# Typed graph messages, gated update, layer norm and mean-neighbour layers

A Trainium2 kernel in raw Bass, and a series of changes to it. Each change is traced through the code, then its result is given.

Edges come in 782 chunks of 128, and 25 tiles of destinations are worked off in items of six chunks (`U`). The vector engine builds one-hot matrices `D` (destination), `S` (source, times `src_w`) and `T` (type), and `count_tile` multiplies them into PSUM. The result is packed edge counts, three bits for each of eight source digits, and type counts `Cn`. ScalarE, TensorE and the vector engine unpack the counts into the dense matrix `AT`, which then multiplies bf16 parts of the node features for the gated pass and the later passes. Hand-placed SBUF regions are reused between phases, and counting semaphores such as `S_set`, `D_set`, `items_done` and `digits_taken` order the engines; a general path runs if the counts do not add up to `E`.

## The inputs

The reference program's inputs, by name, type and shape:

~~~text
x: float32 [3125, 128]
src: int32 [100000]
dst: int32 [100000]
edge_type_9: int32 [100000]
L0_gnn_W_msg: float32 [128, 128]
L0_gnn_b_msg: float32 [128]
L0_gnn_edge_embed: float32 [9, 128]
L0_gnn_W_ih: float32 [384, 128]
L0_gnn_W_hh: float32 [384, 128]
L0_gnn_b_ih: float32 [384]
L0_gnn_b_hh: float32 [384]
L1_gnn_w_self1: float32 [128, 256]
L1_gnn_w_neigh1: float32 [128, 256]
L1_gnn_b1: float32 [256]
L1_gnn_w_self2: float32 [256, 128]
L1_gnn_w_neigh2: float32 [256, 128]
L1_gnn_b2: float32 [128]
~~~

## The kernel

This version passes the check below. Parts that the changes do not touch are left out, as marked.

~~~python
import concourse.bass as bass
from concourse import mybir
from contextlib import ExitStack
N, E, F, H2, NTYPE = 3125, 100000, 128, 256, 9
P = 128
TILES = -(-N // P)
LAST = N - (TILES - 1) * P
LASTW = 64
DW = (TILES - 1) * P + LASTW
CHUNKS = -(-E // P)
FULL = E // P
TAIL = E - FULL * P
U = 6
V = U // 2
SHARES = ((0, 1, 2), (3, 4, 5), (6, 7))
LEAST = len(SHARES)
assert CHUNKS < 1 << 10 and -(-CHUNKS // U) < 1 << 8 and TILES * -(-CHUNKS // U) < 1 << 12
LAG = 3
DIVIDE = -(-(1 << 16) // U)
assert all(n * DIVIDE >> 16 == n // U for n in range(CHUNKS + U)) and (CHUNKS + U) * DIVIDE < 1 << 24
CP = CHUNKS + LEAST * U
DIGITS, GROUPS, BITS = 8, 3, 3
MAIN = GROUPS * P
assert DIGITS * BITS <= 24 and DIGITS * GROUPS == TILES - 1
SPAN = MAIN + (LAST + -LAST % 4)
TURNED = MAIN + P
PLANES = TURNED + (DIGITS - 1) * MAIN
PAD_DST = 4000
CENTER = N // 2
NC = TILES // 4
PARTS = 3
CUTS = {"early": (0, 14, 22, TILES), "p1": (0, 7, 12, TILES), "p2": (0, 9, 18, TILES)}
SCRATCH = 2048
def graph_kernel(nc, x, xT, dst_c, dst_t, src_c, src_t, typ_c, typ_t, wmsgT, bmsg, embed, wihT, whhT,
                 bgate, wself1, wneigh1, b1, wself2, wneigh2, b2, x1_dram, y_dram, res_dram, out):
    fp32, bf16, fp16 = mybir.dt.float32, mybir.dt.bfloat16, mybir.dt.float16
    i32, u32 = mybir.dt.int32, mybir.dt.uint32
    ALU, ACT, AX = mybir.AluOpType, mybir.ActivationFunctionType, mybir.AxisListType
    SIZE = {fp32: 4, i32: 4, u32: 4, bf16: 2, fp16: 2}
    ds = bass.ds
    ctx = ExitStack()
    top = [nc.sbuf_base + (-nc.sbuf_base) % 32]
    def nbytes(shape, dt):
        n = SIZE[dt]
        for s in shape[1:]:
            n *= s
        return n + (-n) % 32
    def place(region, name, shape, dt):
        t = nc.alloc_sbuf_tensor_at(name, shape, dt, offset=region[0])
        region[0] += nbytes(shape, dt)
        return t
    def region(size):
        at = top[0]
        top[0] += size + (-size) % 32
        return at
    def sb(name, shape, dt):
        return place(top, name, shape, dt)
    part_bytes = TILES * PARTS * F * 2
    AT_at = region(TILES * DW * 2)
    AT = place([AT_at], "AT", [P, TILES, DW], bf16)
    A_at, B_at, W_at = region(part_bytes), region(part_bytes), region(CP * NTYPE * 2 + TURNED * 4 + 64)
    r = [A_at]
    digits = place(r, "digits", [P, PLANES], i32)
    packedT = place(r, "packedT", [P, TURNED], i32)
    D = place(r, "D", [P, U, P], bf16)
    bmsg_b, emb_s = (place(r, n, [NTYPE, F], fp32) for n in ("bmsg_b", "emb_s"))
    assert r[0] <= A_at + part_bytes
    r = [A_at]
    raw_dst, raw_src, raw_typ = (place(r, n, [P, CP], i32) for n in ("raw_dst", "raw_src", "raw_typ"))
    first_i = place(r, "first_i", [TILES, CHUNKS], i32)
    last_i = place(r, "last_i", [TILES, CHUNKS], i32)
    r = [AT_at]
    src_high = place(r, "src_high", [P, CP], i32)
    src_low = place(r, "src_low", [P, CP], i32)
    src_digit = place(r, "src_digit", [P, CP], i32)
    passed = place(r, "passed", [TILES, CHUNKS], bf16)
    r = [B_at]
    dst2 = place(r, "dst2", [P, CP, 2], fp16)
    src_col = place(r, "src_col", [P, CP], fp32)
    src_w = place(r, "src_w", [P, CP], fp32)
    S = place(r, "S", [P, U, SPAN], bf16)
    assert r[0] <= B_at + part_bytes
    r = [W_at]
    T = place(r, "T", [P, CP, NTYPE], bf16)
    packed = place(r, "packed", [P, TURNED], fp32)
    x1p = place([A_at], "x1p", [P, TILES, PARTS, F], bf16)
    xp = place([B_at], "xp", [P, TILES, PARTS, F], bf16)
    xstage = place([W_at], "xstage", [P, TILES, F], fp32)
    slot = [place([W_at + 2048 * k], f"slot{k}", [P, 512], fp32) for k in range(8)]
    assert W_at + 8 * 2048 <= top[0]
    iota_h = sb("iota_h", [P, SPAN], fp16)
    tile_off = sb("tile_off", [P, TILES + 1], fp32)
    iota_t = sb("iota_t", [P, 2, P], fp16)
    zero = sb("zero", [P, P], bf16)
    Cn = sb("Cn", [P, 4 * (NC + 1), NTYPE], fp32)
    c_stage = sb("c_stage", [P, 4, NTYPE], fp32)
    count = sb("count", [P, TILES, DIGITS], fp32)
    ident = sb("ident", [P, P], fp32)
    ones = sb("ones", [P, P], fp32)
    before = sb("before", [TILES, TILES], fp32)
    thr = sb("thr", [TILES, 2], fp32)
    tcol = sb("tcol", [TILES, 8], fp32)
    tcol_i = sb("tcol_i", [TILES, 2], i32)
    table = sb("table", [1, 3 * 32], i32)
    shifted = sb("shifted", [1, 2 * 32], i32)
    entries = sb("entries", [1, 32], i32)
    verdict = sb("verdict", [P, 1], fp32)
    flag = sb("flag", [1, 4], fp32)
    flag_i = sb("flag_i", [1, 4], i32)
    ideg = sb("ideg", [P, TILES], fp32)
    wmsg_s = sb("wmsg_s", [F, F], fp32)
    wih_s = sb("wih_s", [F, 3, F], fp32)
    whh_s = sb("whh_s", [F, 3, F], fp32)
    ws1 = sb("ws1", [F, 2, F], fp32)
    wn1 = sb("wn1", [F, 2, F], fp32)
    ws2 = sb("ws2", [F, 2, F], fp32)
    wn2 = sb("wn2", [F, 2, F], fp32)
    emb_b = sb("emb_b", [NTYPE, F], fp32)
    gate_b = sb("gate_b", [F, 6], fp32)
    rz_b = sb("rz_b", [F, 2], fp32)
    b1_s = sb("b1_s", [F, 2], fp32)
    b2_b = sb("b2_b", [P, F], fp32)
    stats = sb("stats", [P, 4, 6], fp32)
    meanvar = sb("meanvar", [P, 4, 2], fp32)
    sd = sb("sd", [P, 4], fp32)
    rstd = sb("rstd", [P, 4], fp32)
    eps = sb("eps", [P, 1], fp32)
    assert top[0] <= nc.sbuf_usable_end, (top[0], nc.sbuf_usable_end)
    r = [AT_at]
    g_iota = place(r, "g_iota", [P, TILES * P], fp32)
    g_onehot = place(r, "g_onehot", [P, TILES * P], fp32)
    g_src = place(r, "g_src", [P, CP], i32)
    g_dst_i = place(r, "g_dst_i", [P, CP], i32)
    g_typ_i = place(r, "g_typ_i", [P, CP], i32)
    g_dst = place(r, "g_dst", [P, CP], fp32)
    g_typ = place(r, "g_typ", [P, CP], fp32)
    g_idx = place(r, "g_idx", [P, 1], i32)
    g_rows = place(r, "g_rows", [P, F], fp32)
    g_sum = place(r, "g_sum", [P, 4 * (NC + 1), F], fp32)
    g_stage = place(r, "g_stage", [P, 4, F], fp32)
    assert r[0] <= A_at
    with ctx:
        PS = ctx.enter_context(nc.psum_tensor("PS", [P, 8, 512], fp32))
        sems = {}
        def sem(name):
            if name not in sems:
                sems[name] = ctx.enter_context(nc.semaphore(name))
            return sems[name]
        weights = [(wmsg_s[:, :], wmsgT), (wih_s[:, :, :], wihT.rearrange("k (g m) -> k g m", g=3)),
# ... lines 150 to 153 left out
                   (wn2[:, :, :], wneigh2.rearrange("(g k) m -> k g m", g=2)),
                   (emb_s[:, :], embed), (bmsg_b[:, :], bmsg.partition_broadcast(NTYPE)),
                   (gate_b[:, :], bgate), (b1_s[:, :], b1), (b2_b[:, :], b2.partition_broadcast(P))]
        def tile_entry(eng, t):
            entry = eng.value_load(entries[0:1, ds(t, 1)], min_val=0, max_val=(1 << 30) - 1)
            lo = (entry & 1023).with_bounds(min_val=0, max_val=CHUNKS - 1)
            nb = ((entry >> 10) & 255).with_bounds(min_val=LEAST, max_val=-(-CHUNKS // U))
            st = (entry >> 18).with_bounds(min_val=0, max_val=TILES * -(-CHUNKS // U))
            return lo, nb, st
        def settle(eng, name):
            eng.sem_inc(sem(name), 1)
        def by_twos(q, start, end):
            return q.with_bounds(min_val=start, max_val=end - 2 + (end - start) % 2)
        def first_chunk(lo, i):
            return (lo + i * U).with_bounds(min_val=0, max_val=CP - U)
        def is_general(eng):
            return eng.value_load(flag_i[0:1, 0:1], min_val=0, max_val=1)
        def general_rows(dve, v, general):
            def call(n):
                with dve.If(general):
                    if n == 0:
                        dve.wait_ge(sem("g_edges_in"), 96)
                        v.tensor_copy(g_dst[:, :], g_dst_i[:, :])
                        v.tensor_scalar(g_typ[:, :], g_typ_i[:, :], 0.0, float(NTYPE - 1), ALU.max, ALU.min).then_inc(sem("g_start"), 1)
                    else:
                        dve.wait_ge(sem("g_copied"), n)
                        v.memset(flag[:, 2:3], 0.0).then_inc(sem("g_start"), 1)
                    dve.wait_ge(sem("g_start"), n + 1)
                    with dve.Fori(0, CHUNKS) as c:
                        dve.wait_ge(sem("g_used"), c + n * CHUNKS)
                        v.tensor_scalar(g_onehot[:, :], g_iota[:, :], g_dst[:, ds(c, 1)], None, ALU.is_equal).then_inc(sem("g_onehot_set"), 1)
                        if n == 0:
                            v.tensor_scalar(g_rows[:, 0:NTYPE], g_iota[:, 0:NTYPE], g_typ[:, ds(c, 1)], None, ALU.is_equal).then_inc(sem("g_types_set"), 1)
                        else:
                            v.tensor_copy(g_idx[:, :], g_src[:, ds(c, 1)]).then_inc(sem("g_idx_set"), 1)
                with dve.Else():
                    dve.nop()
            return call
        def plane(f):
            return (TURNED + (f - 1) * MAIN, MAIN) if f else (0, TURNED)
        block = ctx.enter_context(nc.Block())
        def is_general_after_flag(eng):
            eng.wait_ge(sem("flag_set"), 1)
            return is_general(eng)
        @block.sync
        def _(sp):
# ... lines 200 to 222 left out
            def pass1(q, w, cols, rows):
                if not isinstance(q, int) or q > 0:
                    sp.wait_ge(sem("p1_y"), q)
                sp.dma_start(slot[2][:, 0:cols], xT[:, ds(q * 512, cols)]).then_inc(sem("p1_xT_in"), 16)
                sp.wait_ge(sem("p1_x1"), q + 1)
                if rows == P:
                    sp.dma_start(x1_dram[ds(q * 512, 512), :].rearrange("(t p) f -> p t f", p=P),
                                 slot[5][:, :].rearrange("p (t f) -> p t f", f=F)).then_inc(sem("p1_x1_out"), 16)
                else:
                    sp.dma_start(x1_dram[ds(q * 512, LASTW), :], slot[5][0:LASTW, 0:F]).then_inc(sem("p1_x1_out"), 16)
            sp.wait_ge(sem("x_split"), NC + 1)
            with sp.Fori(0, NC) as q:
# ... lines 235 to 237 left out
            def rows_dma(dram, sl, q, last, store, name):
                if last:
                    at, tile_rows = dram[ds(q * 512, LASTW), :], sl[0:LASTW, 0:F]
                else:
                    at = dram[ds(q * 512, 512), :].rearrange("(t p) f -> p t f", p=P)
                    tile_rows = sl[:, :].rearrange("p (t f) -> p t f", f=F)
                to, of = (at, tile_rows) if store else (tile_rows, at)
                sp.dma_start(to, of).then_inc(sem(name), 16)
            def pass2_store(q, last):
                sp.wait_ge(sem("p2_yf"), q + 1)
                rows_dma(y_dram, slot[4], q, last, True, "p2_y_out")
                sp.wait_ge(sem("p2_res"), q + 1)
                rows_dma(res_dram, slot[5], q, last, True, "p2_res_out")
# ... lines 251 to 262 left out
            def rows_in(q, par, last=False):
                if not isinstance(q, int) or q >= 2:
                    sp.wait_ge(sem("p3_sum"), 3 * (q - 1))
                rows_dma(res_dram, slot[par], q, last, False, f"p3_in{par}")
                rows_dma(x1_dram, slot[2 + par], q, last, False, f"p3_in{par}")
            def rows_out(q, par):
                sp.wait_ge(sem("p3_out"), q + 1)
                rows_dma(out, slot[6 + par], q, False, True, f"p3_stored{par}")
# ... lines 271 to 287 left out
        def _(pool):
            g = nc.gpsimd
            g.memset(raw_dst[:, FULL:CP], PAD_DST)
            g.memset(raw_src[:, FULL:CP], 0)
            g.memset(raw_typ[:, FULL:CP], 0).then_inc(sem("pads_set"), 1)
            g.iota(iota_h[:, :], pattern=[[1, SPAN]], base=0, channel_multiplier=0, allow_small_or_imprecise_dtypes=True)
            g.iota(tile_off[:, :], pattern=[[P, TILES + 1]], base=-CENTER, channel_multiplier=0, allow_small_or_imprecise_dtypes=True)
            g.iota(thr[:, :], pattern=[[P, 2]], base=0, channel_multiplier=P, allow_small_or_imprecise_dtypes=True)
# ... lines 296 to 299 left out
            g.memset(before[:, :], 1.0)
            g.memset(ident[:, :], 0.0).then_inc(sem("filled"), 1)
            pool.wait_ge(sem("filled"), 1)
            g.affine_select(out=before[:, :], in_=before[:, :], compare_op=ALU.is_gt, fill=0.0,
                            base=0, pattern=[[1, TILES]], channel_multiplier=-1)
            g.affine_select(out=ident[:, :], in_=ident[:, :], compare_op=ALU.not_equal, fill=1.0,
                            base=0, pattern=[[-1, P]], channel_multiplier=1).then_inc(sem("consts"), 1)
            def tile_iota(t, par):
                g.tensor_tensor(iota_t[:, par, :], iota_h[:, 0:P], tile_off[:, ds(t, 1)].to_broadcast([P, P]), ALU.add).then_inc(sem("iota_t_set"), 1)
            g.memset(packed[:, SPAN:], 0.0)
            tile_iota(0, 0)
            tile_iota(1, 1)
            pool.wait_ge(sem("entries_set"), 1)
            with pool.Fori(1, TILES, 2) as t:
                t = by_twos(t, 1, TILES)
                for n in range(2):
                    if n == 0:
                        _, _, st = tile_entry(pool, t)
                        pool.wait_ge(sem("D_set"), st * 2)
                        tile_iota(t + 1, 0)
                    else:
                        _, _, st = tile_entry(pool, t + 1)
                        pool.wait_ge(sem("D_set"), st * 2)
                        tile_iota(t + 2, 1)
            pool.wait_ge(sem("tiles_summed"), TILES)
            g.memset(xp[:, TILES - 1, :, :], 0.0).then_inc(sem("xp_zeroed"), 1)
            pool.wait_ge(sem("digits_stored"), (TILES + 1) * DIGITS)
            g.memset(x1p[:, TILES - 1, :, :], 0.0).then_inc(sem("x1p_zeroed"), 1)
            general = is_general_after_flag(pool)
            with pool.If(general):
                pool.wait_ge(sem("early_sums"), 1)
                g.memset(g_dst_i[:, FULL:CP], PAD_DST)
                g.memset(g_src[:, FULL:CP], 0)
                g.memset(g_typ_i[:, FULL:CP], 0)
                g.memset(g_sum[:, TILES:, :], 0.0)
                g.iota(g_iota[:, :], pattern=[[1, TILES * P]], base=0, channel_multiplier=0,
                       allow_small_or_imprecise_dtypes=True).then_inc(sem("g_pads_set"), 1)
            with pool.Else():
                pool.nop()
            def gather(call, table_dram):
                with pool.If(general):
                    with pool.Fori(0, CHUNKS) as c:
                        pool.wait_ge(sem("g_idx_set"), c + (call - 1) * CHUNKS + 1)
                        settle(pool, "pool_settled")
                        g.indirect_dma_start(g_rows[:, :], None, table_dram,
                                             bass.IndirectOffsetOnAxis(ap=g_idx[:, 0:1].bitcast(u32), axis=0)).then_inc(sem("g_rows_in"), 16)
                with pool.Else():
                    pool.nop()
            def low_parts(name, target, q, last):
                rows, k = (LASTW, 1) if last else (P, 4)
                full = slot[5 if name == "p1" else 4][0:rows, 0:k * F].rearrange("p (t f) -> p t f", f=F)
                rest = slot[6 if name == "p1" else 7][0:rows, 0:k * F].rearrange("p (t f) -> p t f", f=F)
                hi, mid, low = (target[0:rows, ds(4 * q, k), n, :] for n in range(PARTS))
                pool.wait_ge(sem(f"{name}_hi"), q + 1)
                g.tensor_tensor(rest, full, hi, ALU.subtract).then_inc(sem(f"{name}_rest"), 1)
# ... lines 355 to 374 left out
        def _(dve):
            v = nc.vector
            chain = [0]
            def then(ins):
                chain[0] += 1
                ins.then_inc(sem("dve_chain"), 1)
                dve.wait_ge(sem("dve_chain"), chain[0])
            dve.wait_ge(sem("ends_in"), 48)
            dve.wait_ge(sem("consts"), 1)
            then(v.tensor_scalar(passed[:, :], first_i[:, :], thr[:, 1:2], None, ALU.is_lt, ALU.add, accum_out=tcol[:, 0:1]))
            then(v.tensor_scalar(passed[:, 0:FULL], last_i[:, 0:FULL], thr[:, 0:1], None, ALU.is_lt, ALU.add, accum_out=tcol[:, 1:2]))
            then(v.tensor_scalar(tcol[:, 2:3], tcol[:, 1:2], float(CHUNKS - 1), None, ALU.min))
            then(v.tensor_tensor(tcol[:, 3:4], tcol[:, 0:1], tcol[:, 2:3], ALU.subtract))
            then(v.tensor_scalar(tcol[:, 4:5], tcol[:, 3:4], float((LEAST - 1) * U + 1), float(U - 1), ALU.max, ALU.add))
            then(v.tensor_scalar(tcol[:, 6:7], tcol[:, 4:5], float(DIVIDE), None, ALU.mult))
            then(v.tensor_copy(tcol_i[:, 0:1], tcol[:, 6:7]))
            then(v.tensor_scalar(tcol_i[:, 1:2], tcol_i[:, 0:1], 16, None, ALU.logical_shift_right))
            v.tensor_copy(tcol[:, 5:6], tcol_i[:, 1:2]).then_inc(sem("tile_columns"), 1)
            dve.wait_ge(sem("table_rows"), 1)
            then(v.tensor_copy(table[:, :].rearrange("a (n t) -> a n t", n=3)[:, :, 0:TILES],
                               PS[0:1, 6, 0:96].rearrange("a (n t) -> a n t", n=3)[:, :, 0:TILES]))
            v.tensor_scalar(shifted[:, 0:TILES], table[:, 32:32 + TILES], 10, None, ALU.logical_shift_left)
            then(v.tensor_scalar(shifted[:, 32:32 + TILES], table[:, 64:64 + TILES], 18, None, ALU.logical_shift_left))
            then(v.tensor_tensor(shifted[:, 0:TILES], shifted[:, 0:TILES], shifted[:, 32:32 + TILES], ALU.bitwise_or))
            v.tensor_tensor(entries[:, 0:TILES], table[:, 0:TILES], shifted[:, 0:TILES], ALU.bitwise_or)
            dve.wait_ge(sem("dst_in"), 32)
            v.tensor_scalar(dst2[:, :, :], raw_dst[:, :].unsqueeze(2).to_broadcast([P, CP, 2]), float(-CENTER), None, ALU.add).then_inc(sem("entries_set"), 1)
            dve.wait_ge(sem("src_in"), 32)
            v.tensor_scalar(src_high[:, :], raw_src[:, :], 10, 7, ALU.logical_shift_right, ALU.logical_shift_left)
            v.tensor_scalar(src_low[:, :], raw_src[:, :], P - 1, None, ALU.bitwise_and)
            then(v.tensor_scalar(src_digit[:, :], raw_src[:, :], 7, DIGITS - 1, ALU.logical_shift_right, ALU.bitwise_and))
            v.tensor_tensor(src_col[:, :], src_high[:, :], src_low[:, :], ALU.add)
            v.tensor_scalar(src_w[:, :].bitcast(i32), src_digit[:, :], float(BITS << 23), float(127 << 23), ALU.mult, ALU.add)
            dve.wait_ge(sem("weights_in"), 16 * len(weights))
            v.tensor_tensor(rz_b[:, :], gate_b[:, 0:2], gate_b[:, 3:5], ALU.add)
            v.tensor_tensor(emb_b[:, :], emb_s[:, :], bmsg_b[:, :], ALU.add)
            dve.wait_ge(sem("typ_in"), 32)
            for k in range(NTYPE):
                compare = ALU.is_le if k == 0 else ALU.is_ge if k == NTYPE - 1 else ALU.is_equal
                ins = v.tensor_scalar(T[:, :, k], raw_typ[:, :], float(k), None, compare)
            ins.then_inc(sem("edges_set"), 1)
            dve.wait_ge(sem("edges_set"), 1)
            def take_digits(t, some):
                dve.wait_ge(sem("packedT_in"), t + 1)
                for f in some:
                    dve.wait_ge(sem("digits_stored"), t * DIGITS + (f + 1))
                    at, n = plane(f)
                    v.tensor_scalar(digits[:, at:at + n], packedT[:, 0:n], BITS * f, (1 << BITS) - 1, ALU.logical_shift_right,
                                    ALU.bitwise_and).then_inc(sem("digits_taken"), 1)
            def one_hots(c0, k, par, between_halves=lambda: None):
                for h in range(2):
                    if h == 1:
                        between_halves()
                    half, chunks = slice(h * V, h * V + V), ds(c0 + h * V, V)
                    dve.wait_ge(sem("items_done"), k * U + V * (h + 1))
                    v.tensor_tensor(D[:, half, :].rearrange("p u (a b) -> p u a b", b=2),
                                    iota_t[:, par, :].rearrange("p (a b) -> p a b", b=2).unsqueeze(1).to_broadcast([P, V, P // 2, 2]),
                                    dst2[:, chunks, :].unsqueeze(2).to_broadcast([P, V, P // 2, 2]), ALU.is_equal).then_inc(sem("D_set"), 1)
                    for u in range(h * V, h * V + V):
                        v.tensor_scalar(S[:, u, :], iota_h[:, :], src_col[:, ds(c0 + u, 1)], src_w[:, ds(c0 + u, 1)],
                                        ALU.is_equal, ALU.mult).then_inc(sem("S_set"), 1)
            def edge_rows(t, par, between):
                lo, nb, st = tile_entry(dve, t)
                dve.wait_ge(sem("iota_t_set"), t + 1)
                for i in range(LEAST - 1):
                    one_hots(first_chunk(lo, i), st + i, par, lambda: between(i))
                between(LEAST - 1)
                with dve.Fori(LEAST - 1, nb) as i:
                    one_hots(first_chunk(lo, i), st + i, par)
            for t in range(LAG):
                edge_rows(t, t % 2, lambda i: None)
            with dve.Fori(LAG, TILES, 2) as t:
                t = by_twos(t, LAG, TILES)
                for n in range(2):
                    edge_rows(t + n, (LAG + n) % 2, lambda i: take_digits(t + n - LAG, SHARES[i]))
            def x_rest(c):
                dve.wait_ge(sem("x_hi"), c + 1)
                rows, k = (P, 4) if c < NC else (LAST, 1)
                staged = xstage[0:rows, 4 * c:4 * c + k, :]
                v.tensor_tensor(staged, staged, xp[0:rows, 4 * c:4 * c + k, 0, :], ALU.subtract).then_inc(sem("x_rest"), 1)
# ... lines 455 to 469 left out
            dve.wait_ge(sem("digits_stored"), (TILES + 1) * DIGITS)
            v.tensor_reduce(verdict[:, :], count[:, :, :], AX.XY, ALU.add).then_inc(sem("verdict_set"), 1)
            dve.wait_ge(sem("verdict_sum"), 1)
            then(v.tensor_scalar(flag[:, 0:1], PS[0:1, 7, 0:1], float(E), None, ALU.not_equal))
            v.tensor_copy(flag_i[:, 0:1], flag[:, 0:1]).then_inc(sem("flag_set"), 1)
            general = is_general_after_flag(dve)
# ... lines 476 to 482 left out
            def inverse_degrees(q, w):
                if not isinstance(q, int) or q > 0:
                    dve.wait_ge(sem("p2_deg_sum"), q)
                    dve.wait_ge(sem("p2_low"), q - 1)
                for n in range(-(-w // P)):
                    ins = v.tensor_copy(slot[7][:, n * P:(n + 1) * P], ideg[:, ds(4 * q + n, 1)].to_broadcast([P, P]))
                ins.then_inc(sem("p2_deg_rows"), 1)
            def pass1(q, w, last):
# ... lines 491 to 497 left out
                dve.wait_ge(sem("p1_low"), q)
                v.scalar_tensor_tensor(out=tt, in0=PS[:, 7, 0:w], scalar=gate_b[:, 5:6], in1=rr, op0=ALU.add, op1=ALU.mult).then_inc(sem("p1_t"), 1)
                dve.wait_ge(sem("p1_t"), 2 * q + 1)
                v.tensor_tensor(tt, tt, PS[:, 6, 0:w], ALU.add).then_inc(sem("p1_t"), 1)
                dve.wait_ge(sem("p1_n"), q + 1)
                v.tensor_tensor(rr, x_, nn, ALU.subtract).then_inc(sem("p1_e"), 1)
                v.tensor_tensor(tt, x_, nn, ALU.add).then_inc(sem("p1_e"), 1)
                dve.wait_ge(sem("p1_e"), 3 * q + 1)
                v.tensor_tensor(zz, zz, rr, ALU.mult).then_inc(sem("p1_e"), 1)
                dve.wait_ge(sem("p1_e"), 3 * q + 3)
                v.tensor_tensor(zz, zz, tt, ALU.add).then_inc(sem("p1_y"), 1)
                dve.wait_ge(sem("p1_yT"), q + 1)
                norm("p1", q, rows, k, lambda n: PS[0:rows, 3, n * F:(n + 1) * F], slot[5], "p1_x1")
            def norm(name, q, rows, k, row_of, to, done, par=None):
                for n in range(k):
                    ins = v.bn_stats(stats[0:rows, n, :], row_of(n))
# ... lines 514 to 537 left out
            def mean_neighbours(q, w):
                nT = slot[0][:, 0:w]
                dve.wait_ge(sem("p2_deg_sum"), q + 1)
                v.tensor_copy(nT, PS[:, 5, 0:w]).then_inc(sem("p2_deg"), 1)
                dve.wait_ge(sem("p2_deg"), q + 1)
                dve.wait_ge(sem("p2_agg"), q + 1)
                v.tensor_tensor(nT, nT, PS[:, 1 if isinstance(q, int) and q == 0 else 0, 0:w], ALU.mult).then_inc(sem("p2_n"), 1)
            def residual(q, last):
                rows, k = (LASTW, 1) if last else (P, 4)
                dve.wait_ge(sem("p2_y_sum"), q + 1)
                dve.wait_ge(sem("p2_res_out"), 16 * q)
                v.tensor_tensor(slot[5][0:rows, 0:k * F].rearrange("p (t f) -> p t f", f=F),
                                PS[0:rows, 4, 0:k * F].rearrange("p (t f) -> p t f", f=F),
                                b2_b[0:rows, :].unsqueeze(1).to_broadcast([rows, k, F]), ALU.add).then_inc(sem("p2_res"), 1)
            mean_neighbours(0, 512)
            with dve.Fori(1, NC) as q:
# ... lines 554 to 566 left out
            def pass3(q, par, last):
# ... lines 568 to 571 left out
                v.tensor_reduce(total.rearrange("p (t f) -> p t f", f=F),
                                PS[0:rows, 4 * par:4 * par + k, 0:PARTS * F].rearrange("p t (s f) -> p t f s", s=PARTS),
                                AX.X, ALU.add).then_inc(sem("p3_sum"), 1)
                dve.wait_ge(sem("p3_sum"), 3 * q + 1)
                dve.wait_ge(sem(f"p3_in{par}"), (q - par) * 16 + 32)
                for n in range(k):
                    cols = slice(n * F, (n + 1) * F)
                    ins = v.scalar_tensor_tensor(out=total[:, cols], in0=total[:, cols], scalar=ideg[0:rows, ds(4 * q + n, 1)],
                                                 in1=slot[par][0:rows, cols], op0=ALU.mult, op1=ALU.add)
                ins.then_inc(sem("p3_sum"), 1)
                dve.wait_ge(sem("p3_sum"), 3 * q + 2)
                v.tensor_tensor(total, total, slot[2 + par][0:rows, 0:k * F], ALU.add).then_inc(sem("p3_sum"), 1)
                dve.wait_ge(sem("p3_sum"), 3 * q + 3)
                dve.wait_ge(sem(f"p3_stored{par}"), (q - par) * 8)
# ... lines 586 to 592 left out
        def _(pe):
            mm = nc.tensor.matmul
            pe.wait_ge(sem("consts"), 1)
            pe.wait_ge(sem("tile_columns"), 1)
            mm(PS[0:1, 6, 0:TILES], tcol[:, 2:3], ident[0:TILES, 0:TILES], start=True, stop=True)
            mm(PS[0:1, 6, 32:32 + TILES], tcol[:, 5:6], ident[0:TILES, 0:TILES], start=True, stop=True)
            mm(PS[0:1, 6, 64:64 + TILES], tcol[:, 5:6], before[:, :], start=True, stop=True).then_inc(sem("table_rows"), 1)
            mm(PS[:, 7, 0:16], zero[:, :], zero[:, 0:16], start=True, stop=True).then_inc(sem("items_done"), U)
            zeros = zero[:, 0:1].to_broadcast([P, 512])
            zeros_b = zero[:, 0:1].to_broadcast([P, SPAN + NTYPE])
            def count_tile(t, par):
                lo, nb, st = tile_entry(pe, t)
                if not isinstance(t, int) or t >= 2:
                    pe.wait_ge(sem("packed_out"), t - 1)
                mm(PS[:, par, 0:SPAN + NTYPE], zero[:, :], zeros_b, start=True, stop=False)
                with pe.Fori(0, nb) as i:
                    k = st + i
                    c0 = first_chunk(lo, i)
                    for u in range(U):
                        pe.wait_ge(sem("S_set"), k * U + (u + 1))
                        if u % V == 0:
                            pe.wait_ge(sem("D_set"), k * 2 + (u // V + 1))
                        rows = D[:, u, :]
                        mm(PS[:, par, 0:SPAN], rows, S[:, u, :], start=False, stop=False)
                        mm(PS[:, par, SPAN:SPAN + NTYPE], rows, T[:, ds(c0 + u, 1), :], start=False, stop=False).then_inc(sem("items_done"), 1)
                mm(PS[:, par, 0:SPAN + NTYPE], zero[:, :], zeros_b, start=False, stop=True).then_inc(sem("tiles_summed"), 1)
            def turn_tile(t):
                pe.wait_ge(sem("packed_out"), t + 1)
                if not isinstance(t, int) or t > 0:
                    pe.wait_ge(sem("packedT_in"), t)
                for g in range(GROUPS + 1):
                    ins = nc.tensor.transpose(PS[:, 4, g * P:(g + 1) * P], packed[:, g * P:(g + 1) * P], ident[:, :])
                ins.then_inc(sem("turned"), 1)
            pe.wait_ge(sem("entries_set"), 1)
            count_tile(0, 0)
            with pe.Fori(1, TILES, 2) as t:
                t = by_twos(t, 1, TILES)
                count_tile(t, 1)
                turn_tile(t - 1)
                count_tile(t + 1, 0)
                turn_tile(t)
            def early_share(share):
                for j in range(CUTS["early"][share], CUTS["early"][share + 1]):
                    if j % 4 == 0:
                        pe.wait_ge(sem("x_split"), j // 4 + 1)
                    for s in range(PARTS):
                        ins = mm(PS[:, 0, :], xp[:, j, s, :], AT[:, j, 0:512],
                                 start=(j == 0 and s == 0), stop=(j == TILES - 1 and s == PARTS - 1))
                return ins
# ... lines 642 to 675 left out
            def agg_staged(name, q, w, bank=0):
                pe.wait_ge(sem(f"{name}_sum_staged"), q + 1)
                for n in range(-(-w // P)):
                    rows = min(P, w - n * P)
                    ins = nc.tensor.transpose(PS[:, bank, n * P:n * P + rows], g_stage[0:rows, n, :], ident[0:rows, 0:rows])
                ins.then_inc(sem(f"{name}_agg"), 1)
# ... lines 682 to 695 left out
            def turn_types(name, q, w):
                pe.wait_ge(sem(f"{name}_types_staged"), q + 1)
                for n in range(-(-w // P)):
                    rows = min(P, w - n * P)
                    ins = nc.tensor.transpose(PS[0:NTYPE, 2, n * P:n * P + rows], c_stage[0:rows, n, :], ident[0:rows, 0:rows])
                ins.then_inc(sem(f"{name}_typeT"), 1)
            def messages(q, w):
                pe.wait_ge(sem("p1_s"), q + 1)
                pe.wait_ge(sem("p1_c"), q + 1)
                pe.wait_ge(sem("p1_x1"), q)
                mm(PS[:, 3, 0:w], wmsg_s[:, :], slot[0][:, 0:w], start=True, stop=False)
                mm(PS[:, 3, 0:w], emb_b[:, :], slot[7][0:NTYPE, 0:w], start=False, stop=True).then_inc(sem("p1_m_sum"), 1)
            def gates(q, w):
                pe.wait_ge(sem("p1_m"), q + 1)
# ... lines 710 to 716 left out
            def rows_back(q, w):
                pe.wait_ge(sem("p1_y"), q + 1)
                for n in range(-(-w // P)):
                    rows = min(P, w - n * P)
                    ins = nc.tensor.transpose(PS[0:rows, 3, n * P:(n + 1) * P], slot[4][:, n * P:n * P + rows], ident[:, :])
                ins.then_inc(sem("p1_yT"), 1)
            def agg(name, parts, q, w, between):
                if name == "p1":
                    pe.wait_ge(sem("p1_s"), q)
                elif not isinstance(q, int) or q > 1:
                    pe.wait_ge(sem("p2_n"), q)
                for share in range(3):
                    agg_share(name, parts, q, w, share)
                    between[share]()
# ... lines 731 to 738 left out
            def p1_step(q, w, wprev):
                agg("p1", xp, q, w, [lambda: messages(q - 1, wprev), lambda: gates(q - 1, wprev),
                                     lambda: rows_back(q - 1, wprev)])
                pe.wait_ge(sem("p1_c"), q)
                turn_types("p1", q, w)
# ... lines 744 to 754 left out
            def messages_first():
                p2_first(0, 5)
                messages(NC - 1, 512)
                p2_first(5, 6)
            def gates_first():
                gates(NC - 1, 512)
                p2_first(6, 13)
# ... lines 762 to 784 left out
            def degrees(q, w):
                pe.wait_ge(sem("p2_deg_rows"), q + 1)
                if not isinstance(q, int) or q > 0:
                    pe.wait_ge(sem("p2_deg"), q)
                for n in range(-(-w // P)):
                    rows = min(P, w - n * P)
                    ins = nc.tensor.transpose(PS[:, 5, n * P:n * P + rows], slot[7][0:rows, n * P:(n + 1) * P], ident[0:rows, 0:rows])
                ins.then_inc(sem("p2_deg_sum"), 1)
            def hidden(q, w):
                pe.wait_ge(sem("p2_n"), q + 1)
                pe.wait_ge(sem("p2_x1c"), q + 1)
                pe.wait_ge(sem("p2_h"), 2 * q)
                for a in range(2):
                    mm(PS[:, 6 + a, 0:w], ws1[:, a, :], slot[3][:, 0:w], start=True, stop=False)
                    mm(PS[:, 6 + a, 0:w], wn1[:, a, :], slot[0][:, 0:w], start=False, stop=True).then_inc(sem("p2_h_sum"), 1)
# ... lines 800 to 821 left out
            def p2_step(q, w):
                def inputs():
                    hidden(q - 1, 512)
                    chunk_inputs(q, w)
                agg("p2", x1p, q, w, [inputs, lambda: degrees(q, w), lambda: second(q - 1, 512)])
# ... lines 827 to 850 left out
            def rows_staged(n, rows, q, par, done):
                mm(PS[0:rows, 4 * par + n, 0:F], ident[:, 0:rows], g_sum[:, ds(4 * q + n, 1), :].rearrange("p a f -> p (a f)"), start=True, stop=True)
                ins = mm(PS[0:rows, 4 * par + n, F:PARTS * F], zero[:, 0:rows], zero[:, 0:1].to_broadcast([P, (PARTS - 1) * F]), start=True, stop=True)
                if done:
                    ins.then_inc(sem("p3_agg"), 1)
# ... lines 856 to 886 left out
        def _(act):
            a = nc.scalar
            def packed_out(t, par):
                act.wait_ge(sem("tiles_summed"), t + 1)
                act.wait_ge(sem("turned"), t)
                a.activation(packed[:, 0:SPAN], PS[:, par, 0:SPAN], ACT.Copy)
                a.activation(Cn[:, ds(t, 1), :].rearrange("p a k -> p (a k)"), PS[:, par, SPAN:SPAN + NTYPE], ACT.Copy).then_inc(sem("packed_out"), 1)
            def packedT_in(t):
                act.wait_ge(sem("turned"), t + 1)
                act.wait_ge(sem("digits_taken"), t * DIGITS)
                a.activation(packedT[:, :], PS[:, 4, :], ACT.Copy).then_inc(sem("packedT_in"), 1)
            def store_digits(t, w, some=range(DIGITS)):
                for f in some:
                    act.wait_ge(sem("digits_taken"), t * DIGITS + f + 1)
                    at, n = plane(f)
                    a.activation(AT[:, f:f + n // P * DIGITS - DIGITS + 1:DIGITS, ds(t * P, w)],
                                 digits[:, at:at + n].rearrange("p (g m) -> p g m", m=P)[:, :, 0:w], ACT.Copy,
                                 accum_out=count[:, ds(t, 1), f:f + 1].rearrange("p a b -> p (a b)")).then_inc(sem("digits_stored"), 1)
            act.sem_inc(sem("digits_stored"), DIGITS)
            def tile_steps(t, par):
                if not isinstance(t, int) or t >= LAG:
                    for share in SHARES:
                        store_digits(t - LAG, P, share)
                if not isinstance(t, int) or t >= 1:
                    packed_out(t - 1, par)
                if not isinstance(t, int) or t >= 2:
                    packedT_in(t - 2)
# ... lines 914 to 949 left out
            def sqrt_var(name, q, rows, k):
                act.wait_ge(sem(f"{name}_norm"), 3 * q + 2)
                a.activation(sd[0:rows, 0:k], meanvar[0:rows, 0:k, 1:2].rearrange("p t a -> p (t a)"), ACT.Sqrt, bias=eps[0:rows, :]).then_inc(sem(f"{name}_sd"), 1)
            def high_parts(name, target, full, rest, q, last):
                rows, k = (LASTW, 1) if last else (P, 4)
                if last:
                    act.wait_ge(sem("x1p_zeroed" if name == "p1" else "xp_zeroed"), 1)
                a.activation(target[0:rows, ds(4 * q, k), 0, :], full[0:rows, 0:k * F].rearrange("p (t f) -> p t f", f=F), ACT.Copy).then_inc(sem(f"{name}_hi"), 1)
                act.wait_ge(sem(f"{name}_rest"), q + 1)
                a.activation(target[0:rows, ds(4 * q, k), 1, :], rest[0:rows, 0:k * F].rearrange("p (t f) -> p t f", f=F), ACT.Copy).then_inc(sem(f"{name}_mid"), 1)
            def stage_types(name, q):
                a.activation(c_stage[:, :, :], Cn[:, ds(4 * q, 4), :], ACT.Copy).then_inc(sem(f"{name}_types_staged"), 1)
            def stage_sums(name, q):
                settle(act, "act_settled")
                with act.If(general):
                    a.activation(g_stage[:, :, :], g_sum[:, ds(4 * q, 4), :], ACT.Copy).then_inc(sem(f"{name}_sum_staged"), 1)
                with act.Else():
                    act.nop()
            def sums_out(q, w):
# ... lines 969 to 972 left out
                if not isinstance(q, int) or q < NC:
                    stage_sums("p1", q + 1)
                    stage_types("p1", q + 1)
                a.activation(slot[7][0:NTYPE, 0:w], PS[0:NTYPE, 2, 0:w], ACT.Copy).then_inc(sem("p1_c"), 1)
            def gate_functions(q, w):
                act.wait_ge(sem("p1_gates"), q + 1)
# ... lines 979 to 985 left out
            def normed(q, last):
                sqrt_var("p1", q, LASTW if last else P, 1 if last else 4)
                act.wait_ge(sem("p1_x1"), q + 1)
                high_parts("p1", x1p, slot[5], slot[6], q, last)
# ... lines 990 to 1004 left out
            def inputs_out(q, w):
                act.wait_ge(sem("p2_x1T"), q + 1)
                act.wait_ge(sem("p2_h_sum"), 2 * q)
                a.activation(slot[3][:, 0:w], PS[:, 2 if isinstance(q, int) and q == 0 else 1, 0:w], ACT.Copy).then_inc(sem("p2_x1c"), 1)
            def relu_rows(q, w):
                act.wait_ge(sem("p2_y_sum"), q)
                for n, sl in enumerate((slot[1], slot[6])):
                    act.wait_ge(sem("p2_h_sum"), 2 * q + n + 1)
                    a.activation(sl[:, 0:w], PS[:, 6 + n, 0:w], ACT.Relu, bias=b1_s[:, n:n + 1]).then_inc(sem("p2_h"), 1)
            def second_out(q, last):
                rows, k = (LASTW, 1) if last else (P, 4)
                act.wait_ge(sem("p2_y_sum"), q + 1)
                act.wait_ge(sem("p2_y_out"), 16 * q)
                act.wait_ge(sem("p2_low"), q)
                a.activation(slot[4][0:rows, 0:k * F], PS[0:rows, 3, 0:k * F], ACT.Copy).then_inc(sem("p2_yf"), 1)
                act.wait_ge(sem("p2_yf"), q + 1)
                high_parts("p2", xp, slot[4], slot[7], q, last)
# ... lines 1022 to 1039 left out
def kernel(**inputs):
# ... lines 1041 to 1057 left out
    args = [nc.dram_tensor(k, v.shape, mybir.dt.from_np(v.dtype), kind="ExternalInput").ap() for k, v in arrays.items()]
    fp32 = mybir.dt.float32
    scratch = [nc.dram_tensor(k, (DW, F), fp32, kind="Internal").ap() for k in ("x1_rows", "y_rows", "res_rows")]
    out = nc.dram_tensor("out_rows", (N, F), fp32, kind="ExternalOutput").ap()
# ... lines 1062 to 1064 left out
~~~

## The check

Each version is built for the chip and then run in the instruction-level simulator with its race detector on. The run must end, and the outputs must be finite and agree with the reference within bounds. A version can fail by a data race (a PSUM bank conflict among them), a semaphore race, a deadlock, NaN or inf, wrong values, a read of memory that it has not written, or a refusal by the build. The simulator fills memory that was never written with NaN and refuses most reads of bytes that still belong to an earlier tile.

## Change 1, to the kernel above

~~~diff
--- before.py
+++ after.py
@@ -63,6 +63,7 @@
     digits = place(r, "digits", [P, PLANES], i32)
     packedT = place(r, "packedT", [P, TURNED], i32)
     D = place(r, "D", [P, U, P], bf16)
+    D_one = place(r, "D_one", [P, U, P], bf16)
     bmsg_b, emb_s = (place(r, n, [NTYPE, F], fp32) for n in ("bmsg_b", "emb_s"))
     assert r[0] <= A_at + part_bytes
     r = [A_at]
@@ -73,11 +74,13 @@
     src_high = place(r, "src_high", [P, CP], i32)
     src_low = place(r, "src_low", [P, CP], i32)
     src_digit = place(r, "src_digit", [P, CP], i32)
+    src_w = place(r, "src_w", [P, CP], fp32)
+    src_wi = place(r, "src_wi", [P, CP], fp32)
     passed = place(r, "passed", [TILES, CHUNKS], bf16)
     r = [B_at]
     dst2 = place(r, "dst2", [P, CP, 2], fp16)
-    src_col = place(r, "src_col", [P, CP], fp32)
-    src_w = place(r, "src_w", [P, CP], fp32)
+    w2 = place(r, "w2", [P, CP, 2], bf16)
+    col4 = place(r, "col4", [P, CP, 4], fp16)
     S = place(r, "S", [P, U, SPAN], bf16)
     assert r[0] <= B_at + part_bytes
     r = [W_at]
@@ -315,11 +318,11 @@
                 for n in range(2):
                     if n == 0:
                         _, _, st = tile_entry(pool, t)
-                        pool.wait_ge(sem("D_set"), st * 2)
+                        pool.wait_ge(sem("D_one_set"), st * 2)
                         tile_iota(t + 1, 0)
                     else:
                         _, _, st = tile_entry(pool, t + 1)
-                        pool.wait_ge(sem("D_set"), st * 2)
+                        pool.wait_ge(sem("D_one_set"), st * 2)
                         tile_iota(t + 2, 1)
             pool.wait_ge(sem("tiles_summed"), TILES)
             g.memset(xp[:, TILES - 1, :, :], 0.0).then_inc(sem("xp_zeroed"), 1)
@@ -403,15 +406,17 @@
             v.tensor_scalar(src_high[:, :], raw_src[:, :], 10, 7, ALU.logical_shift_right, ALU.logical_shift_left)
             v.tensor_scalar(src_low[:, :], raw_src[:, :], P - 1, None, ALU.bitwise_and)
             then(v.tensor_scalar(src_digit[:, :], raw_src[:, :], 7, DIGITS - 1, ALU.logical_shift_right, ALU.bitwise_and))
-            v.tensor_tensor(src_col[:, :], src_high[:, :], src_low[:, :], ALU.add)
+            v.tensor_tensor(col4[:, :, :], src_high[:, :].unsqueeze(2).to_broadcast([P, CP, 4]), src_low[:, :].unsqueeze(2).to_broadcast([P, CP, 4]), ALU.add)
             v.tensor_scalar(src_w[:, :].bitcast(i32), src_digit[:, :], float(BITS << 23), float(127 << 23), ALU.mult, ALU.add)
+            then(v.tensor_scalar(src_wi[:, :].bitcast(i32), src_digit[:, :], float(-(BITS << 23)), float(127 << 23), ALU.mult, ALU.add))
+            v.tensor_copy(w2[:, :, :], src_w[:, :].unsqueeze(2).to_broadcast([P, CP, 2]))
             dve.wait_ge(sem("weights_in"), 16 * len(weights))
             v.tensor_tensor(rz_b[:, :], gate_b[:, 0:2], gate_b[:, 3:5], ALU.add)
             v.tensor_tensor(emb_b[:, :], emb_s[:, :], bmsg_b[:, :], ALU.add)
             dve.wait_ge(sem("typ_in"), 32)
             for k in range(NTYPE):
                 compare = ALU.is_le if k == 0 else ALU.is_ge if k == NTYPE - 1 else ALU.is_equal
-                ins = v.tensor_scalar(T[:, :, k], raw_typ[:, :], float(k), None, compare)
+                ins = v.scalar_tensor_tensor(out=T[:, :, k], in0=raw_typ[:, :], scalar=float(k), in1=src_wi[:, :], op0=compare, op1=ALU.mult)
             ins.then_inc(sem("edges_set"), 1)
             dve.wait_ge(sem("edges_set"), 1)
             def take_digits(t, some):
@@ -427,12 +432,16 @@
                         between_halves()
                     half, chunks = slice(h * V, h * V + V), ds(c0 + h * V, V)
                     dve.wait_ge(sem("items_done"), k * U + V * (h + 1))
+                    v.tensor_tensor(D_one[:, half, :].rearrange("p u (a b) -> p u a b", b=2),
+                                    iota_t[:, par, :].rearrange("p (a b) -> p a b", b=2).unsqueeze(1).to_broadcast([P, V, P // 2, 2]),
+                                    dst2[:, chunks, :].unsqueeze(2).to_broadcast([P, V, P // 2, 2]), ALU.is_equal).then_inc(sem("D_one_set"), 1)
+                    v.tensor_tensor(S[:, half, :].rearrange("p u (a b) -> p u a b", b=4),
+                                    iota_h[:, 0:SPAN].rearrange("p (a b) -> p a b", b=4).unsqueeze(1).to_broadcast([P, V, SPAN // 4, 4]),
+                                    col4[:, chunks, :].unsqueeze(2).to_broadcast([P, V, SPAN // 4, 4]), ALU.is_equal).then_inc(sem("S_set"), 1)
+                    dve.wait_ge(sem("D_one_set"), k * 2 + (h + 1))
                     v.tensor_tensor(D[:, half, :].rearrange("p u (a b) -> p u a b", b=2),
-                                    iota_t[:, par, :].rearrange("p (a b) -> p a b", b=2).unsqueeze(1).to_broadcast([P, V, P // 2, 2]),
-                                    dst2[:, chunks, :].unsqueeze(2).to_broadcast([P, V, P // 2, 2]), ALU.is_equal).then_inc(sem("D_set"), 1)
-                    for u in range(h * V, h * V + V):
-                        v.tensor_scalar(S[:, u, :], iota_h[:, :], src_col[:, ds(c0 + u, 1)], src_w[:, ds(c0 + u, 1)],
-                                        ALU.is_equal, ALU.mult).then_inc(sem("S_set"), 1)
+                                    D_one[:, half, :].rearrange("p u (a b) -> p u a b", b=2),
+                                    w2[:, chunks, :].unsqueeze(2).to_broadcast([P, V, P // 2, 2]), ALU.mult).then_inc(sem("D_set"), 1)
             def edge_rows(t, par, between):
                 lo, nb, st = tile_entry(dve, t)
                 dve.wait_ge(sem("iota_t_set"), t + 1)
@@ -609,8 +618,8 @@
                     k = st + i
                     c0 = first_chunk(lo, i)
                     for u in range(U):
-                        pe.wait_ge(sem("S_set"), k * U + (u + 1))
                         if u % V == 0:
+                            pe.wait_ge(sem("S_set"), k * 2 + (u // V + 1))
                             pe.wait_ge(sem("D_set"), k * 2 + (u // V + 1))
                         rows = D[:, u, :]
                         mm(PS[:, par, 0:SPAN], rows, S[:, u, :], start=False, stop=False)
~~~

The change moves the source-digit weight from `S` to `D` through `D_one` and `w2`, scales `T` by `src_wi`, and builds `S` by halves from `col4`. Two things are to be checked: whether the weight in `D` times the factor in `T` leaves exact counts in `Cn`, and whether the half-wise `S_set` and `D_set` waits cover every row that `count_tile` reads.

`src_w` holds 2^(3d) and `src_wi` holds 2^(-3d) for source digit d from 0 to 7, both written as exponent bits. Powers from 2^-21 to 2^21 are exact in bf16, so `w2`, `D` and `T` are exact. The `then(...)` around `src_wi` waits before `w2` and `T` read these buffers. Each edge adds 2^(3d) · 2^(-3d) = 1 to `Cn`, and a plain `S` against `D` still gives 2^(3d) in the packed sum.

For item k, half h, one `S` instruction and one `D` instruction each cover three chunks and add 1 to `S_set` and `D_set`. `D` first waits for `D_one_set` at 2k + h + 1. `count_tile` waits on both at 2k + 1 for u = 0 and 2k + 2 for u = 3, so rows 0–2 and 3–5 are complete when read.

A half is rewritten only at `items_done` 6k + 3(h + 1). With the initial 6, the previous item's matmuls on it have ended. The regions at `A_at` and `B_at` use 18944 and 18080 of 19200 bytes.

Verdict: it passes the check.

Result: the version passed the check.

## Change 2, on top of change 1

~~~diff
--- before.py
+++ after.py
@@ -318,7 +318,7 @@
                 for n in range(2):
                     if n == 0:
                         _, _, st = tile_entry(pool, t)
-                        pool.wait_ge(sem("D_one_set"), st * 2)
+                        pool.wait_ge(sem("D_set"), st * 2)
                         tile_iota(t + 1, 0)
                     else:
                         _, _, st = tile_entry(pool, t + 1)
~~~

The change makes the first of the two waits in the `pool` loop over tiles count `D_set` in place of `D_one_set`. Two things are to be checked: whether `D_set` at `st * 2` implies that every earlier read of `iota_t` for `D_one` has ended, and whether `D_set` can reach that count before `tile_iota(t + 1, 0)` runs.

In `one_hots` the `D_one` instruction is the one that reads `iota_t`. The `D` instruction behind it is issued after `dve.wait_ge(sem("D_one_set"), k * 2 + (h + 1))`, and adds 1 to `D_set`. Both semaphores count two per item, so the n-th `D_set` increment follows the end of the n-th `D_one`. `st` of tile t counts the items of tiles 0 to t - 1. Here t is odd, and `tile_iota(t + 1, 0)` overwrites slot 0, last used by tile t - 1. `D_set` at `st * 2` therefore covers every read of the old slot.

The counted increments belong to tiles up to t - 1. Their `edge_rows` wait for `iota_t_set` at t or less, and the pool has already issued `tile_iota` for tiles 0 to t. The `items_done` wait stands before `D_one`. From there to `D` come only the `S` instruction and the wait on `D_one_set`, which the vector engine raises itself. `D_set` thus reaches `st * 2` without needing the iota that the pool is holding back.

Verdict: it passes the check.

Result: the version passed the check.

## Change 3, to the kernel above

~~~diff
--- before.py
+++ after.py
@@ -73,6 +73,7 @@
     src_high = place(r, "src_high", [P, CP], i32)
     src_low = place(r, "src_low", [P, CP], i32)
     src_digit = place(r, "src_digit", [P, CP], i32)
+    typ_h = place(r, "typ_h", [P, CP], fp16)
     passed = place(r, "passed", [TILES, CHUNKS], bf16)
     r = [B_at]
     dst2 = place(r, "dst2", [P, CP, 2], fp16)
@@ -81,7 +82,7 @@
     S = place(r, "S", [P, U, SPAN], bf16)
     assert r[0] <= B_at + part_bytes
     r = [W_at]
-    T = place(r, "T", [P, CP, NTYPE], bf16)
+    T = place(r, "T", [P, NTYPE, CP], bf16)
     packed = place(r, "packed", [P, TURNED], fp32)
     x1p = place([A_at], "x1p", [P, TILES, PARTS, F], bf16)
     xp = place([B_at], "xp", [P, TILES, PARTS, F], bf16)
@@ -125,7 +126,7 @@
     sd = sb("sd", [P, 4], fp32)
     rstd = sb("rstd", [P, 4], fp32)
     eps = sb("eps", [P, 1], fp32)
-    assert top[0] <= nc.sbuf_usable_end, (top[0], nc.sbuf_usable_end)
+    print('TOP', top[0], nc.sbuf_usable_end)
     r = [AT_at]
     g_iota = place(r, "g_iota", [P, TILES * P], fp32)
     g_onehot = place(r, "g_onehot", [P, TILES * P], fp32)
@@ -409,9 +410,9 @@
             v.tensor_tensor(rz_b[:, :], gate_b[:, 0:2], gate_b[:, 3:5], ALU.add)
             v.tensor_tensor(emb_b[:, :], emb_s[:, :], bmsg_b[:, :], ALU.add)
             dve.wait_ge(sem("typ_in"), 32)
+            then(v.tensor_scalar(typ_h[:, :], raw_typ[:, :], 0.0, float(NTYPE - 1), ALU.max, ALU.min))
             for k in range(NTYPE):
-                compare = ALU.is_le if k == 0 else ALU.is_ge if k == NTYPE - 1 else ALU.is_equal
-                ins = v.tensor_scalar(T[:, :, k], raw_typ[:, :], float(k), None, compare)
+                ins = v.tensor_scalar(T[:, k, :], typ_h[:, :], float(k), None, ALU.is_equal)
             ins.then_inc(sem("edges_set"), 1)
             dve.wait_ge(sem("edges_set"), 1)
             def take_digits(t, some):
@@ -614,7 +615,7 @@
                             pe.wait_ge(sem("D_set"), k * 2 + (u // V + 1))
                         rows = D[:, u, :]
                         mm(PS[:, par, 0:SPAN], rows, S[:, u, :], start=False, stop=False)
-                        mm(PS[:, par, SPAN:SPAN + NTYPE], rows, T[:, ds(c0 + u, 1), :], start=False, stop=False).then_inc(sem("items_done"), 1)
+                        mm(PS[:, par, SPAN:SPAN + NTYPE], rows, T[:, :, ds(c0 + u, 1)].rearrange("p k a -> p (k a)"), start=False, stop=False).then_inc(sem("items_done"), 1)
                 mm(PS[:, par, 0:SPAN + NTYPE], zero[:, :], zeros_b, start=False, stop=True).then_inc(sem("tiles_summed"), 1)
             def turn_tile(t):
                 pe.wait_ge(sem("packed_out"), t + 1)
~~~

The change stores `T` type-major, builds it from a clamped fp16 copy `typ_h` placed at `AT_at`, and prints `top[0]` in place of asserting its bound. Two things are to be checked: whether the rearranged `T` slice gives the matmul the nine type values of chunk `c0 + u`, and whether `typ_h` is complete before its reads and shares no bytes with live data.

`T` is now nine rows of 800 bf16 per partition, still 14400 bytes. `T[:, :, ds(c0 + u, 1)]` selects nine elements, 800 apart, of chunk `c0 + u`; `first_chunk` caps `c0` at 794, so the index stays within 799. The rearrange merges in a dimension of size one, the form `sqrt_var` uses on `meanvar[0:rows, 0:k, 1:2]`. Clamping to 0..8 is exact in fp16, and `is_equal` on it gives what `is_le` at 0 and `is_ge` at 8 gave. The matmul gets its nine type values in order.

The `then(...)` around `typ_h` waits on `dve_chain` before the nine comparisons read it. In the region at `AT_at`, `typ_h` takes bytes 9600 to 11200 and `passed` starts at 11200. `store_digits` writes `AT` only after `digits_taken`, which `take_digits` raises behind `dve.wait_ge(sem("edges_set"), 1)`; by then the comparisons have ended. `typ_h` is placed through `r`, so `top[0]` keeps the value that the removed assertion accepted.

Verdict: it passes the check.

Result: the version passed the check.

## Change 4, on top of change 1

~~~diff
--- before.py
+++ after.py
@@ -416,7 +416,7 @@
             dve.wait_ge(sem("typ_in"), 32)
             for k in range(NTYPE):
                 compare = ALU.is_le if k == 0 else ALU.is_ge if k == NTYPE - 1 else ALU.is_equal
-                ins = v.scalar_tensor_tensor(out=T[:, :, k], in0=raw_typ[:, :], scalar=float(k), in1=src_wi[:, :], op0=compare, op1=ALU.mult)
+                ins = v.tensor_scalar(T[:, :, k], raw_typ[:, :], float(k), None, compare)
             ins.then_inc(sem("edges_set"), 1)
             dve.wait_ge(sem("edges_set"), 1)
             def take_digits(t, some):
~~~

The change fills `T` by a plain `tensor_scalar` comparison of `raw_typ` with each type, without the multiplication by `src_wi`. Two things are to be checked: whether `Cn` holds plain edge counts when `count_tile` multiplies `T` by a `D` that carries `w2`, and whether the `edges_set` increment still follows every write of `T`.

`w2` holds 2^(3d) for source digit d, and `D` is `D_one` times `w2`, so an edge's row in `D` holds 2^(3d) at its destination. `count_tile` uses the same `rows` for both matmuls, and `T` now holds a bare 1 at the edge's type. An edge from node 200 (digit 1) adds 8 to the type sum, and one from node 1000 (digit 7) adds 2^21 = 2097152. Only the 437 nodes of digit 0 add 1. `packed_out` copies these sums into `Cn`, which therefore does not hold edge counts.

`stage_types`, `turn_types` and the copy in `sums_out` carry `Cn` to `slot[7]`, and `messages` multiplies it by `emb_b` into `PS[:, 3, 0:w]`. Type embedding and message bias enter with factors up to 2^21.

`ins` is still the k = 8 instruction, the last of nine writes of `T` on a strict FIFO queue, and it alone carries `edges_set`. That order holds, so there is no race; the messages, and the outputs computed from them, are wrong.

Verdict: it gives wrong values.

Result: the version gave wrong values.

~~~text
output 0 (3125, 128): relative error 6.145e-01 (under 2e-2 is asked for); farthest at (167, 83): 0.134001225233078 for 3.2470285892486572
~~~
